# A change to a kernel

A Trainium2 kernel in raw Bass. Each change is traced through the code before it is run; then its result is given, and at the end why.

## The inputs

From the reference program:

~~~python
kernel_name = 'mk_adaln_d1_jaxref_r8_8dd2cb'
~~~

The reference program's inputs, by name, type and shape:

~~~text
L0_attn_feature: float32 [32, 256, 128]
L0_attn_wq_w: float32 [128, 128]
L0_attn_wq_b: float32 [128]
L0_attn_w2_w: float32 [128]
L0_attn_w2_b: float32 [1]
L0_attn_ln_g: float32 [128]
L0_attn_ln_b: float32 [128]
L0_ffn_router_w: float32 [128, 8]
L0_ffn_router_b: float32 [8]
L0_ffn_W1: float32 [8, 128, 512]
L0_ffn_b1: float32 [8, 512]
L0_ffn_W2: float32 [8, 512, 128]
L0_ffn_b2: float32 [8, 128]
L0_c: float32 [32, 128]
L0_wmod: float32 [128, 768]
~~~

## The kernel

This version passes the check below. Parts that the changes do not touch are left out, as marked.

~~~python
from contextlib import ExitStack
import concourse.bass as bass
from concourse import mybir
F32 = mybir.dt.float32
I32 = mybir.dt.int32
U32 = mybir.dt.uint32
ALU = mybir.AluOpType
ACT = mybir.ActivationFunctionType
AX = mybir.AxisListType
B, T, D = 32, 256, 128
W = 64
TB = 16
NBLK = T // TB
NSLOT = W // TB
G, GB = 4, B // 4
E, F = 8, 512
FC = F // 128
TOK = B * TB
NTOK = B * T
NROWT = NBLK * G
NSCAN = NBLK - NSLOT
LN_EPS = 1e-5
NFIRST = B // 4
MASKED = -1e37
TAKEN = -3e38
Q32 = 32
BY_QUADRANT = [g * GB + b8 for b8 in range(GB) for g in range(G)]
BY_QUADRANT_KEYS = [(g * GB + b8, k) for b8 in range(GB) for k in range(2) for g in range(G)]
CHUNKS = ((0, 6, 56), (6, 4, 42), (10, 3, 32), (13, 3, 32))
TILE0 = [sum(c[2] for c in CHUNKS[:n]) for n in range(len(CHUNKS))]
NTILES = sum(c[2] for c in CHUNKS)
MAXB = max(c[1] for c in CHUNKS)
MAXR = G * MAXB
MAXT = max(c[2] for c in CHUNKS)
RING = 8
LEAD = 5
for _blk0, _nb, _nt in CHUNKS:
    assert _nt >= 2 * G * _nb + E - 1
SEGMENTS = ((0, 3, None, 0, None), (3, 7, 0, 14, None), (7, 10, 1, 14, 0), (10, 12, 2, 16, 1))
TAIL = ((3, 32, (10, 11, 12)),)
TICKS = 21
STEP0 = 2
NEXT_Q = STEP0 + 8
STREAMS = {}
# ... lines 45 to 61 left out
def ring_uses(k, q):
    return (k - q + RING - 1) // RING
OUT, HIDDEN, RELU, OUTPUT, DONE = 1, 2, 3, 4, 5
def packed(k):
    return min(k // 2, 8)
CHUNK_USES = {}
WORD0, PACK = {}, {}
NWORDS = _streams()
def adaln_block_kernel(nc, feature, wq_w, wq_b, w2_w, w2_b, ln_g, ln_b, router_w, router_b,
                       W1, b1, W2, b2, c, wmod, out):
    h2_dram = nc.dram_tensor("h2_dram", [NTOK, D], F32, kind="Internal").ap()
    y_dram = nc.dram_tensor("y_dram", [1 + 2 * NTOK + 128 * NTILES + RING, D], F32, kind="Internal").ap()
    with ExitStack() as ctx:
        def sb(name, shape, dtype=F32):
            return ctx.enter_context(nc.sbuf_tensor(name, shape, dtype))
        def sem(name):
            return ctx.enter_context(nc.semaphore(name))
        ps_h = ctx.enter_context(nc.psum_tensor("ps_h", [128, 2, 512], F32))
        ps_y = ctx.enter_context(nc.psum_tensor("ps_y", [128, 512], F32))
        ps_x = ctx.enter_context(nc.psum_tensor("ps_x", [128, 512], F32))
        ps_wide = ctx.enter_context(nc.psum_tensor("ps_wide", [128, 1024], F32))
        ps_scan = ctx.enter_context(nc.psum_tensor("ps_scan", [128, 512], F32))
        ps_epi = ctx.enter_context(nc.psum_tensor("ps_epi", [128, 512], F32))
        x_sb = sb("x_sb", [128, NBLK, G, D])
        h_T = sb("h_T", [128, NBLK, TOK])
        w1_sb = sb("w1_sb", [128, E, F + FC])
        w2_sb = sb("w2_sb", [128, E, FC, D])
        ring_rows = sb("ring_rows", [128, 2, GB, D])
        ring_T = sb("ring_T", [128, B, W])
        q_blk = sb("q_blk", [128, B, Q32])
        score = sb("score", [128, GB, W])
        prob = score
        o_rows = sb("o_rows", [128, GB, D])
        s_T = sb("s_T", [128, GB, 2, Q32])
        r_pad = sb("r_pad", [128, TB + 1, Q32])
        cross = sb("cross", [128, TB + 1, Q32])
        prod = sb("prod", [128, TB + 1, TB])
        wgt = sb("wgt", [128, TB, TB])
        coef = sb("coef", [128, Q32, Q32])
        v_rows = sb("v_rows", [128, GB, D])
        prob_T = sb("prob_T", [128, GB, 2, Q32])
        mask = sb("mask", [128, NSLOT, W])
        below = sb("below", [128, TB])
        diag = sb("diag", [128, TB])
        unit = sb("unit", [128, 2 * TB - 1])
        ident = sb("ident", [128, 128])
        small = sb("small", [128, 16 * TB])
        m_score, m_old, z_part, z_zero, m_rel = (small[:, 8 * k:8 * k + 8] for k in range(5))
        neg_max = small[:, 64:64 + TB]
        z_new, z_inv = small[:, 136:137], small[:, 144:145]
        tmp_r = sb("tmp_r", [128, TB, GB])
        tmp_d = sb("tmp_d", [128, TB, GB])
        col = sb("col", [128, TB + 1])
        gate_T = sb("gate_T", [128, 512])
# ... lines 116 to 250 left out
        s_sT = sem("s_sT")
# ... lines 252 to 257 left out
        s_o_ps = sem("s_o_ps")
        s_o = sem("s_o")
        s_r_ps = sem("s_r_ps")
        s_r = sem("s_r")
        s_cross = sem("s_cross")
        s_max = sem("s_max")
        s_e = sem("s_e")
        s_prod = sem("s_prod")
        s_sum = sem("s_sum")
        s_zsum = sem("s_zsum")
        s_zinv = sem("s_zinv")
        s_col = sem("s_col")
        s_row = sem("s_row")
        s_coef = sem("s_coef")
        s_v_ps = sem("s_v_ps")
        s_v = sem("s_v")
        s_vT_ps = sem("s_vT_ps")
        s_vT = sem("s_vT")
        s_ring = sem("s_ring")
        s_h2a = sem("s_h2a")
        s_h2r = sem("s_h2r")
        s_h2st = sem("s_h2st")
        s_h2ps = sem("s_h2ps")
        s_h2 = sem("s_h2")
        s_route = sem("s_route")
        s_pick = sem("s_pick")
        s_rank = sem("s_rank")
        s_hi = sem("s_hi")
        s_oh = sem("s_oh")
# ... lines 287 to 302 left out
        def wait_apart(eng, semaphore, value):
            value = value if isinstance(value, int) else eng.snap(value)
            eng.wait_ge(s_const, 1)
            eng.wait_ge(semaphore, value)
        def load_rows(eng, n):
            eng.dma_start(rows_in[n % 4], feature[4 * n:4 * (n + 1)].rearrange("b (h p) d -> p (b h) d", p=128)
                          ).then_inc(s_x2[n % 4], 16)
        def norm_banks(n):
            return (ps_x, ps_y) if n % 2 == 0 else (ps_scan, ps_epi)
        @block.sync
        def _(sp):
# ... lines 314 to 321 left out
            sp.dma_start(w2b_col[:, :], w2_b.rearrange("(d a) -> d a", a=1).to_broadcast([128, 1])
                         ).then_inc(s_attn_w, 16)
            sp.dma_start(lng_bc, ln_g.rearrange("(a d) -> a d", a=1).to_broadcast([128, D])).then_inc(s_attn_w, 16)
            sp.dma_start(lnb_bc, ln_b.rearrange("(a d) -> a d", a=1).to_broadcast([128, D])).then_inc(s_attn_w, 16)
            sp.dma_start(rw_sb[:, :], router_w).then_inc(s_router, 16)
            sp.dma_start(rb_sb[:, :], router_b.rearrange("(a e) -> a e", a=1).to_broadcast([128, E])
# ... lines 328 to 339 left out
            def store_values(s):
                slot = s % NSLOT
                sp.wait_ge(s_v, 2 * s + 2)
                for g in range(G):
                    row = Q32 * g + TB * (slot % 2)
                    sp.dma_start(ring_rows[row:row + TB, slot // 2, :, :],
                                 v_rows[Q32 * g:Q32 * g + TB, :, :]).then_inc(s_ring, 16)
            def store_h2(blk):
                sp.wait_ge(s_h2r, blk + 1)
                sp.dma_start(h2_dram[TOK * blk:TOK * (blk + 1), :].rearrange("(g p) d -> p g d", p=128),
                             h2_row[:, :, :]).then_inc(s_h2st, 16)
            def load_results(blk):
# ... lines 352 to 360 left out
                for k in range(2):
                    rows = 1 + k * NTOK + TOK * blk
                    sp.dma_start(yc[:, b, k, :, :],
                                 y_dram[rows:rows + TOK, :].rearrange("(g p) d -> p g d", p=128)
                                 ).then_inc(s_yc[b], 16)
            def store_result(blk):
                sp.wait_ge(s_res, blk + 1)
                for g in range(G):
                    sp.dma_start(out[GB * g:GB * (g + 1), TB * blk:TB * (blk + 1), :],
                                 yc[:, blk % 2, 0, g, :]).then_inc(s_out[blk % 2], 16)
            for blk in range(NSLOT - 1):
                store_h2(blk)
            for s0, s1, _, _, comb in SEGMENTS:
                for s in range(s0, s1):
                    first = None if comb is None else CHUNKS[comb][0] + 2 * (s - s0)
                    if first is not None:
                        load_results(first)
                        load_results(first + 1)
                        store_result(first)
                    store_h2(s + NSLOT - 1)
                    if first is not None:
                        store_result(first + 1)
                    store_values(s)
            store_h2(NBLK - 1)
            rest = range(TAIL[0][2][0], NBLK)
            for blk in rest[:2]:
                load_results(blk)
            for blk in rest:
                store_result(blk)
                if blk + 2 in rest:
                    load_results(blk + 2)
            sp.wait_ge(s_ring, 16 * G * NSCAN + ROWS0)
            sp.wait_ge(s_h2st, 16 * NBLK + SEED)
            for b in range(2):
# ... lines 395 to 398 left out
        def _(pool):
            n = [0]
            def order(ins):
                ins.then_inc(s_pool, 1)
                n[0] += 1
                pool.wait_ge(s_pool, n[0])
            order(pool.memset(ident[:, :], 0.0))
            order(pool.affine_select(out=ident[:, :], in_=ident[:, :], compare_op=ALU.not_equal, fill=1.0,
                                     base=0, pattern=[[-1, 128]], channel_multiplier=1))
            pool.sem_inc(s_ident, 1)
            order(pool.memset(mask[:, :, :], 0.0))
            order(pool.memset(below[:, :], 1.0))
            order(pool.memset(diag[:, :], 0.0))
            order(pool.memset(unit[:, :], 0.0))
            order(pool.memset(q_blk[:, :, :], 0.0))
            order(pool.memset(r_pad[:, 0:TB, :], 0.0))
            order(pool.memset(r_pad[:, TB, :], 1.0))
            order(pool.memset(coef[:, :, :], 0.0))
            order(pool.memset(eps_t[:, :], LN_EPS))
            order(pool.memset(mhalf[:, :], -0.5))
            order(pool.memset(minus1[:, :], -1.0))
            for e in range(E):
                order(pool.memset(rank_w[:, e:e + 1], float(E - e)))
            for i in range(8):
                order(pool.memset(pow8[:, i:i + 1], float(8 ** i)))
            pool.wait_ge(s_pool, n[0])
            order(pool.memset(unit[:, TB - 1:TB], 1.0))
            for g in range(G):
                rows = slice(Q32 * g, Q32 * (g + 1))
                order(pool.affine_select(out=below[rows, :], in_=below[rows, :], compare_op=ALU.is_gt, fill=0.0,
                                         base=0, pattern=[[-1, TB]], channel_multiplier=1))
                order(pool.affine_select(out=diag[rows, :], in_=diag[rows, :], compare_op=ALU.not_equal, fill=1.0,
                                         base=0, pattern=[[-1, TB]], channel_multiplier=1))
                for q in range(NSLOT):
                    m = mask[rows, q, TB * q:TB * (q + 1)]
                    order(pool.affine_select(out=m, in_=m, compare_op=ALU.is_ge, fill=MASKED,
                                             base=0, pattern=[[1, TB]], channel_multiplier=-1))
# ... lines 436 to 486 left out
            def scatter(key, n):
                _, k, _, tile0, _ = STREAMS[key]
                q = n % k % RING
                pool.wait_ge(s_yo, tile0 + n + 1 + SEED2)
                pool.indirect_dma_start(y_dram, bass.IndirectOffsetOnAxis(give_row[:, tile0 + n:tile0 + n + 1], 0),
                                        y_out[:, q, :], None).then_inc(s_give[q], 16)
            def begin(key):
                pool.wait_ge(s_tabs, STREAMS[key][0] + 1)
                blk0, nb, _ = CHUNKS[STREAMS[key][0]]
                pool.wait_ge(s_h2st, 16 * (blk0 + nb) + SEED)
                for n in range(LEAD):
                    gather(key, n)
            def body(blk, key, it):
                k, times = STREAMS[key][1:3] if key else (0, 0)
                for t in range(TICKS if blk is not None else k + DONE + 1):
                    if blk is not None and t == 1:
                        rstd_of(2 * blk + 1)
                    if blk is not None and t == EPI_NORM - 1:
                        rstd_of(2 * blk + 2)
                    if t < k and it * k + t + LEAD < k * times:
                        gather(key, it * k + t + LEAD)
                    if 0 <= t - DONE < k:
                        scatter(key, it * k + t - DONE)
# ... lines 510 to 522 left out
        def _(act):
# ... lines 524 to 541 left out
            def tanh_values(blk, slot, done):
                wait_apart(act, s_yT, blk + SEED)
                wait_apart(act, s_vT, done)
                act.activation(gate_T[:, :].rearrange("p (b t) -> p b t", t=TB),
                               ring_T[:, :, bass.ds(slot * TB, TB)], ACT.Tanh).then_inc(s_tanh, 1)
            def scale_attn(blk):
                act.wait_ge(s_rs, 2 * blk + 1)
                for g in range(G):
                    m = act.activation(z_sb[:, g, :], ps_epi[:, D * g:D * (g + 1)], ACT.Identity,
                                       scale=rstd[:, g:g + 1], bias=nmr[:, g:g + 1])
                m.then_inc(s_z, 1)
            def normalise(blk, g):
                if g == 0:
                    wait_apart(act, s_rs, 2 * blk + 2)
                act.activation(z_sb[:, g, :], x_sb[:, blk, g, :], ACT.Identity,
                               scale=rstd[:, g:g + 1], bias=nmr[:, g:g + 1]).then_inc(s_xn, 1)
            def h2_cols(blk):
                act.wait_ge(s_h2ps, blk + 1)
                act.activation(h2_T[:, :], ps_epi[:, :], ACT.Copy).then_inc(s_h2, 1)
            def top_exp(blk):
                act.wait_ge(s_rt, blk * N_RT + RT_DTOP)
                act.activation(etop, dtop, ACT.Exp).then_inc(s_etop, 1)
            def queries_out(s):
                act.wait_ge(s_q_ps, s + 1)
                act.activation(q_blk[:, :, 0:TB], ps_scan[:, :].rearrange("p (b t) -> p b t", t=TB), ACT.Identity,
                               scale=w2_col[:, 0:1], bias=wqb_w2[:, 0:1]).then_inc(s_q, 1)
            def window_exp(s):
                act.wait_ge(s_cen, s + 1)
                act.activation(prob[:, :, :], score[:, :, :], ACT.Exp).then_inc(s_p, 1)
            def zero_exp(s):
                act.activation(z_zero, m_old, ACT.Exp, scale=-1.0, bias=w2b_col[:, 0:1]).then_inc(s_ez, 1)
            def old_rows(s):
                act.wait_ge(s_o_ps, s + 1 + SEED)
                act.activation(o_rows[:, :, :], ps_wide[:, :].rearrange("p (b d) -> p b d", d=D),
                               ACT.Copy).then_inc(s_o, 1)
            def values_out(s, half):
                act.wait_ge(s_v_ps, 2 * s + 1 + half)
                if half == 0:
                    act.wait_ge(s_ring, 16 * G * s + ROWS0)
                act.activation(v_rows[:, 4 * half:4 * half + 4, :],
                               ps_wide[:, 512 * half:512 * (half + 1)].rearrange("p (b d) -> p b d", d=D),
                               ACT.Copy).then_inc(s_v, 1)
            def step_exp(s, j):
                act.wait_ge(s_max, s * TB + j + 1)
                act.activation(wgt[:, j, 0:j + 1], cross[:, 0:j + 1, j], ACT.Exp,
                               bias=neg_max[:, j:j + 1]).then_inc(s_e, 1)
            def tile_cols(n, i):
                act.wait_ge(s_xTp, n + i + 1)
                act.wait_ge(s_h1, n + i + 1)
                act.activation(x_T[:, i % 2, :], ps_x[:, 0:128], ACT.Copy).then_inc(s_xT, 1)
            def relu(n, i, f):
                if f == 0:
                    act.wait_ge(s_h1, n + i + 1 + SEED2)
                    act.wait_ge(s_y, n + i + 1)
                m = act.activation(hid[:, i % 2, f, :], ps_h[:, i % 2, 128 * f:128 * (f + 1)], ACT.Relu,
                                   bias=w1_cur[:, i % 3, F + f:F + f + 1])
                if f == FC - 1:
                    m.then_inc(s_hid, 1)
            def tile_out(n, i, used):
                act.wait_ge(s_y, n + i + 1 + SEED2)
                act.wait_ge(s_give[i % RING], 16 * used + 16)
                act.activation(y_out[:, i % RING, :], ps_y[:, 0:128], ACT.Copy).then_inc(s_yo, 1)
            def body(s, blk, done, scan, key, it, n):
                k = STREAMS[key][1] if key else 0
                for t in range(TICKS if blk is not None else k + DONE + 1):
                    if blk is not None and t == 0:
                        tanh_values(blk, blk % NSLOT, done)
                    if scan:
                        if t == 0:
                            window_exp(s)
                            zero_exp(s)
                        if STEP0 <= t < STEP0 + TB:
                            step_exp(s, t - STEP0)
                    i = t - DONE
                    if 0 <= i < k:
                        tile_out(n, i, STREAMS[key][4][i % RING] + it * ring_uses(k, i % RING) + i // RING)
                    if scan:
                        if t == STEP0 + 2:
                            old_rows(s)
                        if t == NEXT_Q:
                            queries_out(s + 1)
                        if t == STEP0 + TB:
                            values_out(s, 0)
                            values_out(s, 1)
                    if blk is not None:
                        if t == 1:
                            scale_attn(blk)
                        if EPI_NORM <= t < EPI_NORM + G:
                            normalise(blk, t - EPI_NORM)
                        if t == EPI_LOGITS:
                            h2_cols(blk)
                        if t == STEP0 + TB:
                            top_exp(blk)
                    if 0 <= t - OUT < k:
                        tile_cols(n, t - OUT)
                    if 0 <= t - RELU < k:
                        for f in range(FC):
                            relu(n, t - RELU, f)
# ... lines 640 to 652 left out
        def _(pe):
# ... lines 654 to 656 left out
            pe.transpose(ps_epi[:, B:B + E * FC], b1_rows, ident[0:E * FC, 0:E * FC])
            pe.transpose(ps_epi[:, 0:B], c_silu, ident[0:B, 0:B]).then_inc(s_ct, 1)
            pe.wait_ge(s_pro, PRO_CT)
            for n, k in enumerate((0, 1)):
# ... lines 661 to 669 left out
            def transpose_groups(dst, src, sem_done):
                for g in range(G):
                    m = pe.transpose(dst[:, 128 * g:128 * (g + 1)], src[:, 128 * g:128 * (g + 1)], ident[:, :])
                m.then_inc(sem_done, 1)
# ... lines 674 to 683 left out
            for half in range(2):
                if half:
                    pe.wait_ge(s_ring, 1)
                else:
                    pe.wait_ge(s_vT, SEED2)
                    pe.wait_ge(s_pro, PRO_GATES)
                for b in range(B):
# ... lines 691 to 694 left out
            def y_to_rows(blk):
                pe.wait_ge(s_yT, blk + 1 + SEED)
                transpose_groups(ps_epi, y_T, s_ytok)
            def h2_to_cols(blk):
                pe.wait_ge(s_h2r, blk + 1)
                for g in range(G):
                    m = pe.transpose(ps_epi[:, 128 * g:128 * (g + 1)], h2_row[:, g, :], ident[:, :])
                m.then_inc(s_h2ps, 1)
            def logits(blk):
                pe.wait_ge(s_h2, blk + 1)
                for g in range(G):
                    m = pe.matmul(ps_epi[:, E * g:E * (g + 1)], h2_T[:, 128 * g:128 * (g + 1)], rw_sb[:, :],
                                  start=True, stop=True)
                m.then_inc(s_lg, 1)
            def queries(s):
                pe.wait_ge(s_r, s * N_R + SEED)
                pe.matmul(ps_scan[:, :], wq_sb[:, :], h_T[:, (s + NSLOT) % NBLK, :], start=True,
                          stop=True).then_inc(s_q_ps, 1)
            def scores(s):
                pe.wait_ge(s_q, s + 1)
                wait_apart(pe, s_vT, 2 * s + SEED2)
                for b in BY_QUADRANT:
                    g, b8 = b // GB, b % GB
                    m = pe.matmul(ps_wide[Q32 * g:Q32 * (g + 1), W * b8:W * (b8 + 1)], q_blk[:, b, :],
                                  ring_T[:, b, :], start=True, stop=True)
                m.then_inc(s_s_ps, 1)
            def cross_scores(s):
                wait_apart(pe, s_sT, s + 1)
                wait_apart(pe, s_pT, s + 1)
                for b, k in BY_QUADRANT_KEYS:
                        g, b8 = b // GB, b % GB
                        quad = slice(Q32 * g, Q32 * (g + 1))
                        m = pe.matmul(ps_scan[quad, TB * b8:TB * (b8 + 1)], s_T[quad, b8, k, :],
                                      prob_T[quad, b8, k, 0:TB], start=(k == 0), stop=(k == 1))
                m.then_inc(s_r_ps, 1)
            def weigh_old(s):
                for b, k in BY_QUADRANT_KEYS:
                        g, b8 = b // GB, b % GB
                        quad = slice(Q32 * g, Q32 * (g + 1))
                        m = pe.matmul(ps_wide[quad, D * b8:D * (b8 + 1)], prob_T[quad, b8, k, :],
                                      ring_rows[quad, k, b8, :], start=(k == 0), stop=(k == 1))
                m.then_inc(s_o_ps, 1)
            def values(s, half):
                wait_apart(pe, s_coef, s + 1)
                pe.wait_ge(s_o, s + 1)
                for b8 in range(4 * half, 4 * half + 4):
                    for g in range(G):
                        rows = slice(Q32 * g, Q32 * g + TB)
                        m = pe.matmul(ps_wide[Q32 * g:Q32 * (g + 1), D * b8:D * (b8 + 1)], coef[rows, :, b8],
                                      o_rows[rows, b8, :], start=True, stop=True)
                m.then_inc(s_v_ps, 1)
            def values_to_cols(s, half):
                pe.wait_ge(s_v, 2 * s + 1 + half)
                for b8 in range(4 * half, 4 * half + 4):
                    m = pe.transpose(ps_wide[:, 128 * b8:128 * (b8 + 1)], v_rows[:, b8, :], ident[:, :])
                m.then_inc(s_vT_ps, 1)
            def route(n):
                blk0, nb, nt = CHUNKS[n]
                t0, nr = G * blk0, G * nb
                pe.wait_ge(s_pick, n + 1)
                pe.matmul(ps_epi[:, 0:E * nr], lower[:, :], pick[:, 0:nr, :], start=True, stop=True)
                pe.matmul(ps_epi[:, 256:256 + E * nr], ones[:, :], pick[:, 0:nr, :], start=True,
                          stop=True).then_inc(s_rank, 1)
                for m in range(2 * t0, 2 * (t0 + nr)):
                    q, c, r = m // 4, m // 2 % 2, m % 2
                    pe.wait_ge(s_oh, q + 1)
                    pe.matmul(ps_epi[:, 0:nt], oh_lo[q % 2][:, c, r, :], oh_hi[q % 2][:, c, r, 0:nt],
                              start=(m == 2 * t0), stop=(m == 2 * (t0 + nr) - 1)).then_inc(s_tab, 1)
                pe.wait_ge(s_tabs, n + 1)
            def tile_transpose(n, i, used):
                pe.wait_ge(s_xg[i % RING], 16 * used + 16)
                pe.wait_ge(s_xT, n + i + 1)
                pe.transpose(ps_x[:, 0:128], xg[:, i % RING, :], ident[:, :]).then_inc(s_xTp, 1)
            def tile_hidden(n, i):
                pe.wait_ge(s_xT, n + i + 1 + SEED)
# ... lines 770 to 775 left out
            def tile_output(n, i, e):
                pe.wait_ge(s_hid, n + i + 1 + SEED2)
                pe.wait_ge(s_yo, n + i + SEED2)
                for f in range(FC):
                    pe.matmul(ps_y[:, 0:128], hid[:, i % 2, f, :], w2_sb[:, e, f, :], start=(f == 0), stop=False)
                pe.matmul(ps_y[:, 0:128], ones[0:1, :], b2_sb[0:1, e, :], start=False, stop=True).then_inc(s_y, 1)
            pe.wait_ge(s_attn_w, 16 * 6)
            pe.wait_ge(s_router, 16 * 3)
            pe.wait_ge(s_w1, 16)
            pe.wait_ge(s_w2, 16 * E)
            def body(s, blk, scan, key, it, n):
                k = STREAMS[key][1] if key else 0
                m = packed(k)
                words = [pe.value_load(experts[0:1, bass.ds(it * (k // m) + WORD0[key] + w, 1)], min_val=0,
                                       max_val=8 ** m - 1) for w in range(k // m)] if k else []
                for t in range(TICKS if blk is not None else k + DONE + 1):
                    if scan:
                        if t == 0:
                            scores(s)
                            pe.wait_ge(s_ring, 16 * G * s + ROWS0)
                        if t == 1:
                            cross_scores(s)
                            weigh_old(s)
                        if t == NEXT_Q:
                            queries(s + 1)
                        if t == STEP0 + TB:
                            for half in range(2):
                                values(s, half)
                            for half in range(2):
                                values_to_cols(s, half)
                    if blk is not None:
                        if t == 0:
                            y_to_rows(blk)
                        if t == EPI_COLS:
                            h2_to_cols(blk)
                        if t == EPI_LOGITS:
                            logits(blk)
                    i = t - HIDDEN
                    if 0 <= i < k:
                        tile_hidden(n, i)
                    i = t - OUTPUT
                    if 0 <= i < k:
                        tile_output(n, i, words[i // m] // 8 ** (i % m) % 8)
                    if t < k:
                        tile_transpose(n, t, STREAMS[key][4][t % RING] + it * ring_uses(k, t % RING) + t // RING)
            queries(0)
            with pe.Fori(0, NSLOT - 1) as blk:
                body(None, blk, False, None, 0, 0)
            for n, (s0, s1, chunk, k, _) in enumerate(SEGMENTS):
                key = ("seg", n) if chunk is not None else None
                with pe.Fori(s0, s1) as s:
                    tile = s * k + (STREAMS[key][3] - s0 * k) if key else 0
                    body(s, s + NSLOT - 1, True, key, s - s0, tile)
                if n < len(CHUNKS) - 1:
                    route(n)
            body(None, NBLK - 1, False, None, 0, 0)
# ... lines 832 to 836 left out
        def _(dve):
            n = [0]
            def order(ins):
                ins.then_inc(s_pro, 1)
                n[0] += 1
                dve.wait_ge(s_pro, n[0])
# ... lines 843 to 877 left out
            def first_scale(k):
                dve.wait_ge(s_rstd1, 2 * k + 2)
                for i in range(8):
                    n_th = 8 * k + i
                    m = dve.tensor_scalar(rows_in[k % 4][:, i, :], rows_in[k % 4][:, i, :], mv_all[:, n_th, 0:1],
                                          rstd_all[:, n_th:n_th + 1], ALU.subtract, ALU.mult)
                m.then_inc(s_xn1, 1)
            first_stats(0)
            first_stats(1)
            def clip(dst, src):
                order(dve.tensor_copy(ga_sb, src))
                order(dve.scalar_tensor_tensor(ga_abs, ga_sb, -1.0, ga_sb, ALU.mult, ALU.max))
                order(dve.tensor_scalar(ga_abs, ga_abs, 0.25, None, ALU.max))
                order(dve.tensor_scalar(ga_sgn, ga_sb, 0.0, 2.0, ALU.is_ge, ALU.mult))
                order(dve.scalar_tensor_tensor(dst, ga_sgn, -1.0, ga_abs, ALU.add, ALU.mult))
# ... lines 893 to 910 left out
            for q in range(NSLOT):
                m = dve.tensor_copy(ring_T[:, :, TB * q:TB * (q + 1)],
                                    h_T[:, q, :].rearrange("p (b t) -> p b t", t=TB))
            m.then_inc(s_vT, 1)
            dve.sem_inc(s_vT, 1)
            for half in range(2):
                dve.wait_ge(s_rows_ps, half + 1)
                dve.tensor_copy(ring_rows[:, half, :, :], ps_wide[:, :].rearrange("p (b d) -> p b d", d=D)
                                ).then_inc(s_ring, 1)
            by_batch = "p (b t) -> p b t"
            def gate_h(blk):
                dve.wait_ge(s_tanh, blk + 1)
                dve.scalar_tensor_tensor(y_T[:, :], gate_T[:, :], 1.0, h_T[:, blk, :], ALU.add,
                                         ALU.mult).then_inc(s_yT, 1)
# ... lines 925 to 932 left out
            def stats_attn(blk):
                dve.wait_ge(s_ytok, blk + 1)
                norm_stats(lambda g: ps_epi[:, D * g:D * (g + 1)], blk + 1)
# ... lines 936 to 965 left out
            def over_e(v):
                return v.unsqueeze(2).to_broadcast([128, G, E])
            def over_g(v):
                return v.unsqueeze(1).to_broadcast([128, G, E])
            def route_a(blk):
                k = [0]
                def step(ins):
                    ins.then_inc(s_rt, 1)
                    k[0] += 1
                    dve.wait_ge(s_rt, blk * N_RT + k[0])
                dve.wait_ge(s_lg, blk + 1)
                step(dve.tensor_tensor(logit, ps_epi[:, 0:G * E].rearrange("p (g e) -> p g e", e=E),
                                       over_g(rb_sb[:, :]), ALU.add))
                hots = [hot[:, bass.ds(blk * G, G), :] for hot in (hot1, hot2)]
                for lg, eq, key, hot, top, arg in ((logit, eq1, key1, hots[0], top1, arg1),
                                                   (logit2, eq2, key2, hots[1], top2, arg2)):
                    if lg is logit2:
                        step(dve.scalar_tensor_tensor(logit2, hots[0], TAKEN, logit, ALU.mult, ALU.add))
                    step(dve.tensor_reduce(top, lg, AX.X, ALU.max))
                    step(dve.tensor_tensor(eq, lg, over_e(top), ALU.is_equal))
                    step(dve.tensor_tensor(key, eq, over_g(rank_w[:, :]), ALU.mult))
                    step(dve.tensor_reduce(arg, key, AX.X, ALU.max))
                    step(dve.tensor_tensor(hot, over_g(rank_w[:, :]), over_e(arg), ALU.is_equal))
                ins = dve.tensor_tensor(dtop, top2, top1, ALU.subtract)
                ins.then_inc(s_rt, 1)
                assert k[0] + 1 == RT_DTOP
            def route_b(blk):
                k = [RT_DTOP]
                def step(ins, last=False):
                    ins.then_inc(s_rt, 1)
                    k[0] += 1
                    if not last:
                        dve.wait_ge(s_rt, blk * N_RT + k[0])
                dve.wait_ge(s_etop, blk + 1)
                step(dve.tensor_scalar(dsum[:, :], etop, 1.0, None, ALU.add))
                step(dve.reciprocal(g1_all[:, bass.ds(blk * G, G)], dsum[:, :]))
                step(dve.tensor_tensor(g2_all[:, bass.ds(blk * G, G)], etop, g1_all[:, bass.ds(blk * G, G)],
                                       ALU.mult), last=True)
                assert k[0] == N_RT
            n_route = [0]
            def route(n):
# ... lines 1007 to 1011 left out
                def step(ins):
                    ins.then_inc(s_route, 1)
                    n_route[0] += 1
                    dve.wait_ge(s_route, n_route[0])
                dve.wait_ge(s_rt, N_RT * (blk0 + nb))
                dve.tensor_tensor(pick[:, 0:nr, :], hot1[:, rows, :], hot2[:, rows, :], ALU.add).then_inc(s_pick, 1)
                dve.wait_ge(s_rank, n + 1)
                rank = ps_epi[:, 0:E * nr].rearrange("p (r e) -> p r e", e=E)
# ... lines 1020 to 1041 left out
                step(dve.tensor_copy(hi_f[:, :, rows], part_i[:, 1, :, 0:nr]))
                dve.wait_ge(s_ring, 16 * G * SEGMENTS[n][1] + ROWS0)
                for q in range(t0 // 2, (t0 + nr) // 2):
                    two, h = slice(2 * q, 2 * q + 2), q % 2
# ... lines 1046 to 1079 left out
            def tile_weights(n, i, e):
                wait_apart(dve, s_hid, n + (i if i >= 3 else SEED2))
                dve.tensor_copy(w1_cur[:, i % 3, :], w1_sb[:, e, :]).then_inc(s_w1c, 1)
            def combine(i, blk, b, half):
                g = i % G
                y1, y2 = yc[:, b, 0, g, :], yc[:, b, 1, g, :]
                if i == 0:
                    dve.wait_ge(s_yc[b], 32 * half + 32)
                if i >= G:
                    dve.wait_ge(s_cmb, 15 * blk + i - G + 1)
# ... lines 1090 to 1092 left out
                    dve.scalar_tensor_tensor(y1, y2, g2_all[:, bass.ds(blk * G + g, 1)], y1, ALU.mult,
                                             ALU.add).then_inc(s_cmb, 1)
                elif i < 3 * G:
                    dve.tensor_tensor(y1, y1, g_ffn[:, g, :], ALU.mult).then_inc(s_cmb, 1)
                else:
                    m = dve.tensor_tensor(y1, y1, x_sb[:, blk, g, :], ALU.add)
                    m.then_inc(s_cmb if i < 4 * G - 1 else s_res, 1)
            def window_max(s):
                dve.wait_ge(s_s_ps, s + 1)
                dve.scalar_tensor_tensor(score[:, :, :], ps_wide[:, 0:512].rearrange("p (b k) -> p b k", k=W),
                                         w2b_col[:, 0:1],
                                         mask[:, s % NSLOT, :].unsqueeze(1).to_broadcast([128, GB, W]),
                                         ALU.add, ALU.add).then_inc(s_sm, 1)
                dve.wait_ge(s_sm, s * N_SM + 1)
                dve.tensor_reduce(m_score, score[:, :, :], AX.X, ALU.max).then_inc(s_sm, 1)
                dve.wait_ge(s_sm, s * N_SM + 2)
                dve.tensor_scalar(m_old, m_score, w2b_col[:, 0:1], None, ALU.max).then_inc(s_sm, 1)
                dve.wait_ge(s_sm, s * N_SM + 3)
                dve.tensor_tensor(score[:, :, :], score[:, :, :], m_old.unsqueeze(2).to_broadcast([128, GB, W]),
                                  ALU.subtract).then_inc(s_cen, 1)
                dve.transpose(s_T[:, :, :, :].rearrange("p b k i -> p (b k) i"),
                              ps_wide[:, 0:512].rearrange("p (n c) -> p n c", c=Q32)).then_inc(s_sT, 1)
            def window_sum(s):
                dve.wait_ge(s_p, s + SEED + 1)
                dve.wait_ge(s_o_ps, s + SEED)
                dve.transpose(prob_T[:, :, :, :].rearrange("p b k i -> p (b k) i"),
                              prob[:, :, :].rearrange("p b (k c) -> p (b k) c", c=Q32)).then_inc(s_pT, 1)
                dve.tensor_scalar(m_rel, m_old, w2b_col[:, 0:1], None, ALU.subtract).then_inc(s_sm, 1)
                dve.wait_ge(s_sm, s * N_SM + 4)
                dve.tensor_tensor(tmp_d[:, :, :], diag[:, :].unsqueeze(2).to_broadcast([128, TB, GB]),
                                  m_rel.unsqueeze(1).to_broadcast([128, TB, GB]), ALU.mult).then_inc(s_sm, 1)
                dve.tensor_reduce(z_part, prob[:, :, :], AX.X, ALU.add).then_inc(s_sm, 1)
                dve.wait_ge(s_sm, s * N_SM + 6)
                dve.wait_ge(s_ez, s + 1)
                dve.tensor_tensor(r_pad[:, TB, 0:GB], z_part, z_zero, ALU.add).then_inc(s_sm, 1)
            def build_system(s):
                dve.wait_ge(s_r_ps, s + 1)
                r_v = ps_scan[:, 0:GB * TB].rearrange("p (b j) -> p j b", j=TB)
                dve.tensor_tensor(tmp_r[:, :, :], r_v, below[:, :].unsqueeze(2).to_broadcast([128, TB, GB]),
                                  ALU.mult).then_inc(s_r, 1)
                dve.wait_ge(s_r, s * N_R + SEED + 1)
                dve.wait_ge(s_sm, (s + 1) * N_SM)
                dve.tensor_tensor(r_pad[:, 0:TB, 0:GB], tmp_r[:, :, :], tmp_d[:, :, :], ALU.add).then_inc(s_r, 1)
                dve.wait_ge(s_r, s * N_R + SEED + 2)
                dve.transpose(cross[:, :, :], r_pad[:, :, :]).then_inc(s_r, 1)
                dve.wait_ge(s_r, s * N_R + SEED + 3)
                dve.tensor_copy(cross[:, 0:TB, TB], cross[:, TB, 0:TB]).then_inc(s_cross, 1)
            def step_max(s, j):
                if j == 0:
                    dve.wait_ge(s_cross, s + 1)
                else:
                    dve.wait_ge(s_col, s * TB + j)
                dve.tensor_reduce(neg_max[:, j:j + 1], cross[:, 0:j + 1, j], AX.X, ALU.max,
                                  negate=True).then_inc(s_max, 1)
            def step_mix(s, j, place):
                dve.wait_ge(s_e, s * TB + j + 1)
                if j:
                    dve.wait_ge(s_row, s * TB + j)
                dve.tensor_tensor(prod[:, :, 0:j + 1], cross[:, 0:j + 1, 0:TB + 1].rearrange("p l i -> p i l"),
                                  wgt[:, j, 0:j + 1].unsqueeze(1).to_broadcast([128, TB + 1, j + 1]),
                                  ALU.mult).then_inc(s_prod, 1)
                place(4 * j + 1)
# ... lines 1155 to 1159 left out
                place(4 * j + 2)
                dve.wait_ge(s_zinv, s * TB + j + 1)
                dve.tensor_scalar(cross[:, j, 0:TB + 1], col[:, :], z_inv, None, ALU.mult).then_inc(s_col, 1)
                place(4 * j + 3)
            def step_row(s, j):
                dve.scalar_tensor_tensor(cross[:, 0:j + 1, j], wgt[:, j, 0:j + 1], z_inv,
                                         unit[:, TB - 1 - j:TB], ALU.mult, ALU.mult).then_inc(s_row, 1)
            def coefficients(s):
                dve.wait_ge(s_row, s * TB + TB)
                dve.transpose(coef[:, 0:TB, :], cross[:, 0:TB, :]).then_inc(s_coef, 1)
            def values_cols(s, half):
                wait_apart(dve, s_vT_ps, 2 * s + 1 + half)
                dve.tensor_copy(ring_T[:, :, bass.ds((s % NSLOT) * TB, TB)].rearrange(
                                    "p (g b) t -> p g b t", g=G)[:, :, 4 * half:4 * half + 4, :],
                                ps_wide[:, 512 * half:512 * (half + 1)].rearrange(
                                    "p (b g t) -> p g b t", g=G, t=Q32)[:, :, :, 0:TB]).then_inc(s_vT, 1)
            dve.wait_ge(s_router, 16 * 3)
            dve.wait_ge(s_w1, 16)
            dve.wait_ge(s_const, 1)
            dve.wait_ge(s_shift, 1)
            def body(s, blk, scan, key, it, n, comb):
                k = STREAMS[key][1] if key else 0
                m = packed(k)
                words = [dve.value_load(experts[0:1, bass.ds(it * (k // m) + WORD0[key] + w, 1)], min_val=0,
                                        max_val=8 ** m - 1) for w in range(k // m)] if k else []
                def place(p):
                    if blk is not None and p < 4 * TB:
                        epilogue(p, blk)
                    if p % 2 and p // 32 < len(comb):
                        combine(p % 32 // 2, *comb[p // 32])
                for t in range(TICKS if blk is not None else k + DONE):
                    j = t - STEP0
                    if blk is not None and t == 0:
                        gate_h(blk)
                    if scan and t == 0:
                        window_max(s)
                    if scan and t == 1:
                        window_sum(s)
                    if blk is not None and t == 1:
                        stats_attn(blk)
                    if scan and t == 1:
                        build_system(s)
                    if scan and 0 <= j < TB:
                        step_max(s, j)
                        if j:
                            step_row(s, j - 1)
                        if 0 <= t - OUT < k:
                            i = t - OUT
                            tile_weights(n, i, words[i // m] // 8 ** (i % m) % 8)
                        place(4 * j)
                        step_mix(s, j, place)
                    elif j >= 0 and not scan:
                        for p in range(4):
                            place(4 * j + p)
                    if scan and j == TB:
                        dve.wait_ge(s_col, s * TB + TB)
                        step_row(s, TB - 1)
                        coefficients(s)
                    if blk is not None and j == TB:
                        route_a(blk)
                    if scan and j == TB:
                        values_cols(s, 0)
                        values_cols(s, 1)
                    if blk is not None and j == TB:
                        route_b(blk)
                    i = t - OUT
                    if 0 <= i < k and not (scan and 0 <= j < TB):
                        tile_weights(n, i, words[i // m] // 8 ** (i % m) % 8)
            with dve.Fori(0, NSLOT - 1) as blk:
                body(None, blk, False, None, 0, 0, ())
            for n, (s0, s1, chunk, k, comb) in enumerate(SEGMENTS):
                key = ("seg", n) if chunk is not None else None
                with dve.Fori(s0, s1) as s:
                    tile = s * k + (STREAMS[key][3] - s0 * k) if key else 0
                    pair = ()
                    if comb is not None:
                        first = CHUNKS[comb][0]
                        assert first % 2 == 0
                        pair = [(s * 2 + (first - 2 * s0 + b), b, s + (first // 2 - s0)) for b in range(2)]
                    body(s, s + NSLOT - 1, True, key, s - s0, tile, pair)
                if n < len(CHUNKS) - 1:
                    route(n)
# ... lines 1242 to 1249 left out
SEED = 1
SEED2 = 2
ROWS0 = 2
PRO_SILU, PRO_CT, PRO_GATES = 3, 4, 19
RT_DTOP, N_RT = 13, 16
N_SM, N_R = 7, 3
EPI_NORM = STEP0 + 8
EPI_COLS = STEP0 + 14
EPI_LOGITS = STEP0 + 15
P_SCALE, P_RES, P_STATS, P_AGGR, P_MOD, P_SHIFT = 0, 8, 16, 24, 40, 48
_INS = ['L0_attn_feature', 'L0_attn_wq_w', 'L0_attn_wq_b', 'L0_attn_w2_w', 'L0_attn_w2_b', 'L0_attn_ln_g',
        'L0_attn_ln_b', 'L0_ffn_router_w', 'L0_ffn_router_b', 'L0_ffn_W1', 'L0_ffn_b1', 'L0_ffn_W2',
        'L0_ffn_b2', 'L0_c', 'L0_wmod']
_OUTS = [((32, 256, 128), 'float32')]
def kernel(**inputs):
# ... lines 1265 to 1270 left out
    for name in _INS:
        a = _np.ascontiguousarray(inputs[name])
        arrays[f"in_{name}_dram"] = a
        args.append(nc.dram_tensor(f"in_{name}_dram", a.shape, _mybir.dt.from_np(a.dtype), kind="ExternalInput").ap())
    for i, (shape, dtype) in enumerate(_OUTS):
        dt = _mybir.dt.from_np(_np.dtype(dtype))
        args.append(nc.dram_tensor(f"out_{i}_dram", shape, dt, kind="ExternalOutput").ap())
# ... lines 1278 to 1282 left out
~~~

## The check

Each version is built for the chip and then run in the instruction-level simulator with its race detector on. The run must end, and the outputs must be finite and agree with the reference within bounds. A version can fail by a data race, a semaphore race, a deadlock, NaN or inf, wrong values, a read of memory that it has not written, or a refusal by the build. The simulator fills memory that was never written with NaN and refuses most reads of bytes that still belong to an earlier tile.

## Change 1, to the kernel above

~~~diff
--- before.py
+++ after.py
@@ -274,6 +274,7 @@
         s_vT_ps = sem("s_vT_ps")
         s_vT = sem("s_vT")
         s_ring = sem("s_ring")
+        s_rows = sem("s_rows")
         s_h2a = sem("s_h2a")
         s_h2r = sem("s_h2r")
         s_h2st = sem("s_h2st")
@@ -368,6 +369,10 @@
                 for g in range(G):
                     sp.dma_start(out[GB * g:GB * (g + 1), TB * blk:TB * (blk + 1), :],
                                  yc[:, blk % 2, 0, g, :]).then_inc(s_out[blk % 2], 16)
+            def rows_stored(blocks):
+                sp.wait_ge(s_ring, 16 * G * blocks + ROWS0)
+                sp.sem_inc(s_rows, 1)
+            rows_stored(0)
             for blk in range(NSLOT - 1):
                 store_h2(blk)
             for s0, s1, _, _, comb in SEGMENTS:
@@ -381,6 +386,7 @@
                     if first is not None:
                         store_result(first + 1)
                     store_values(s)
+                    rows_stored(s + 1)
             store_h2(NBLK - 1)
             rest = range(TAIL[0][2][0], NBLK)
             for blk in rest[:2]:
@@ -579,7 +585,7 @@
                 if half == 0:
                     act.wait_ge(s_ring, 16 * G * s + ROWS0)
                 act.activation(v_rows[:, 4 * half:4 * half + 4, :],
-                               ps_wide[:, 512 * half:512 * (half + 1)].rearrange("p (b d) -> p b d", d=D),
+                               ps_wide[:, 512 * (1 - half):512 * (2 - half)].rearrange("p (b d) -> p b d", d=D),
                                ACT.Copy).then_inc(s_v, 1)
             def step_exp(s, j):
                 act.wait_ge(s_max, s * TB + j + 1)
@@ -715,7 +721,7 @@
                 wait_apart(pe, s_vT, 2 * s + SEED2)
                 for b in BY_QUADRANT:
                     g, b8 = b // GB, b % GB
-                    m = pe.matmul(ps_wide[Q32 * g:Q32 * (g + 1), W * b8:W * (b8 + 1)], q_blk[:, b, :],
+                    m = pe.matmul(ps_scan[Q32 * g:Q32 * (g + 1), W * b8:W * (b8 + 1)], q_blk[:, b, :],
                                   ring_T[:, b, :], start=True, stop=True)
                 m.then_inc(s_s_ps, 1)
             def cross_scores(s):
@@ -728,26 +734,32 @@
                                       prob_T[quad, b8, k, 0:TB], start=(k == 0), stop=(k == 1))
                 m.then_inc(s_r_ps, 1)
             def weigh_old(s):
+                wait_apart(pe, s_rows, s + 1)
                 for b, k in BY_QUADRANT_KEYS:
                         g, b8 = b // GB, b % GB
                         quad = slice(Q32 * g, Q32 * (g + 1))
                         m = pe.matmul(ps_wide[quad, D * b8:D * (b8 + 1)], prob_T[quad, b8, k, :],
                                       ring_rows[quad, k, b8, :], start=(k == 0), stop=(k == 1))
                 m.then_inc(s_o_ps, 1)
-            def values(s, half):
+            def values_cols(s):
                 wait_apart(pe, s_coef, s + 1)
                 pe.wait_ge(s_o, s + 1)
+                for half in range(2):
+                    for b8 in range(4 * half, 4 * half + 4):
+                        for g in range(G):
+                            rows, b = slice(Q32 * g, Q32 * g + TB), g * GB + b8
+                            m = pe.matmul(ps_wide[:, TB * b:TB * (b + 1)], o_rows[rows, b8, :],
+                                          coef[rows, 0:TB, b8], start=True, stop=True)
+                    m.then_inc(s_vT_ps, 1)
+            def values_rows(s, half):
+                if half:
+                    wait_apart(pe, s_vT, 2 * s + 2 + SEED2)
                 for b8 in range(4 * half, 4 * half + 4):
                     for g in range(G):
-                        rows = slice(Q32 * g, Q32 * g + TB)
-                        m = pe.matmul(ps_wide[Q32 * g:Q32 * (g + 1), D * b8:D * (b8 + 1)], coef[rows, :, b8],
+                        rows, at = slice(Q32 * g, Q32 * g + TB), D * ((b8 + 4) % 8)
+                        m = pe.matmul(ps_wide[Q32 * g:Q32 * (g + 1), at:at + D], coef[rows, :, b8],
                                       o_rows[rows, b8, :], start=True, stop=True)
                 m.then_inc(s_v_ps, 1)
-            def values_to_cols(s, half):
-                pe.wait_ge(s_v, 2 * s + 1 + half)
-                for b8 in range(4 * half, 4 * half + 4):
-                    m = pe.transpose(ps_wide[:, 128 * b8:128 * (b8 + 1)], v_rows[:, b8, :], ident[:, :])
-                m.then_inc(s_vT_ps, 1)
             def route(n):
                 blk0, nb, nt = CHUNKS[n]
                 t0, nr = G * blk0, G * nb
@@ -790,19 +802,16 @@
                                        max_val=8 ** m - 1) for w in range(k // m)] if k else []
                 for t in range(TICKS if blk is not None else k + DONE + 1):
                     if scan:
-                        if t == 0:
-                            scores(s)
-                            pe.wait_ge(s_ring, 16 * G * s + ROWS0)
                         if t == 1:
                             cross_scores(s)
                             weigh_old(s)
                         if t == NEXT_Q:
                             queries(s + 1)
                         if t == STEP0 + TB:
-                            for half in range(2):
-                                values(s, half)
-                            for half in range(2):
-                                values_to_cols(s, half)
+                            values_cols(s)
+                            values_rows(s, 0)
+                            scores(s + 1)
+                            values_rows(s, 1)
                     if blk is not None:
                         if t == 0:
                             y_to_rows(blk)
@@ -819,6 +828,7 @@
                     if t < k:
                         tile_transpose(n, t, STREAMS[key][4][t % RING] + it * ring_uses(k, t % RING) + t // RING)
             queries(0)
+            scores(0)
             with pe.Fori(0, NSLOT - 1) as blk:
                 body(None, blk, False, None, 0, 0)
             for n, (s0, s1, chunk, k, _) in enumerate(SEGMENTS):
@@ -1099,7 +1109,7 @@
                     m.then_inc(s_cmb if i < 4 * G - 1 else s_res, 1)
             def window_max(s):
                 dve.wait_ge(s_s_ps, s + 1)
-                dve.scalar_tensor_tensor(score[:, :, :], ps_wide[:, 0:512].rearrange("p (b k) -> p b k", k=W),
+                dve.scalar_tensor_tensor(score[:, :, :], ps_scan[:, :].rearrange("p (b k) -> p b k", k=W),
                                          w2b_col[:, 0:1],
                                          mask[:, s % NSLOT, :].unsqueeze(1).to_broadcast([128, GB, W]),
                                          ALU.add, ALU.add).then_inc(s_sm, 1)
@@ -1111,7 +1121,7 @@
                 dve.tensor_tensor(score[:, :, :], score[:, :, :], m_old.unsqueeze(2).to_broadcast([128, GB, W]),
                                   ALU.subtract).then_inc(s_cen, 1)
                 dve.transpose(s_T[:, :, :, :].rearrange("p b k i -> p (b k) i"),
-                              ps_wide[:, 0:512].rearrange("p (n c) -> p n c", c=Q32)).then_inc(s_sT, 1)
+                              ps_scan[:, :].rearrange("p (n c) -> p n c", c=Q32)).then_inc(s_sT, 1)
             def window_sum(s):
                 dve.wait_ge(s_p, s + SEED + 1)
                 dve.wait_ge(s_o_ps, s + SEED)
@@ -1169,10 +1179,11 @@
                 dve.transpose(coef[:, 0:TB, :], cross[:, 0:TB, :]).then_inc(s_coef, 1)
             def values_cols(s, half):
                 wait_apart(dve, s_vT_ps, 2 * s + 1 + half)
+                some = slice(4 * half, 4 * half + 4)
                 dve.tensor_copy(ring_T[:, :, bass.ds((s % NSLOT) * TB, TB)].rearrange(
-                                    "p (g b) t -> p g b t", g=G)[:, :, 4 * half:4 * half + 4, :],
-                                ps_wide[:, 512 * half:512 * (half + 1)].rearrange(
-                                    "p (b g t) -> p g b t", g=G, t=Q32)[:, :, :, 0:TB]).then_inc(s_vT, 1)
+                                    "p (g b) t -> p g b t", g=G)[:, :, some, :],
+                                ps_wide[:, 0:512].rearrange("p (g b t) -> p g b t", g=G, t=TB)[:, :, some, :]
+                                ).then_inc(s_vT, 1)
             dve.wait_ge(s_router, 16 * 3)
             dve.wait_ge(s_w1, 16)
             dve.wait_ge(s_const, 1)
@@ -1215,11 +1226,11 @@
                         dve.wait_ge(s_col, s * TB + TB)
                         step_row(s, TB - 1)
                         coefficients(s)
-                    if blk is not None and j == TB:
-                        route_a(blk)
                     if scan and j == TB:
                         values_cols(s, 0)
                         values_cols(s, 1)
+                    if blk is not None and j == TB:
+                        route_a(blk)
                     if blk is not None and j == TB:
                         route_b(blk)
                     i = t - OUT
~~~

### Trace

1. Hunks in order.
 - New semaphore `s_rows`.
 - SP gains `rows_stored(blocks)`, called with 0 before the first `store_h2`, and with `s + 1` after each `store_values(s)`.
 - ACT `values_out` swaps halves: half 0 reads `ps_wide` columns 512:1024, half 1 reads 0:512.
 - PE `scores` writes `ps_scan` instead of `ps_wide[0:512]`.
 - PE `weigh_old` waits on `s_rows`. `values` and `values_to_cols` become `values_cols` (direct transposed product into `ps_wide[0:512]`) and `values_rows` (halves swapped).
 - PE body: `scores` and the `s_ring` wait leave t == 0; `scores(s + 1)` sits between `values_rows(s, 0)` and `values_rows(s, 1)`; `scores(0)` follows `queries(0)`.
 - DVE `window_max` reads `ps_scan`; DVE `values_cols` reads `ps_wide[:, 0:512]` for both halves, and is called before `route_a`.

2. `s_rows`. `rows_stored(0)` waits for `s_ring` >= 2, given by the two DVE copies into `ring_rows`, then makes `s_rows` 1. `weigh_old(0)` waits for 1. For s = 5, SP has passed `s_ring` >= 64*5 + 2 = 322, after `store_values(4)`, and `s_rows` is 6, which `wait_apart(pe, s_rows, s + 1)` asks for. For s = 11 the wait is 12, given after `store_values(10)`. The full multiple of 16 per DMA is awaited, so the rows have landed. No later store can add to the count early: SP issues all of them itself. Closed.

3. Does `rows_stored(0)` block SP before something the DVE copies need? What follows it in SP is `store_h2`, whose source comes from the block epilogue. The input loads printed come before it. Nothing printed closes a cycle.

4. `ps_scan` over a step. `scores(s)` fills it; `window_max(s)` reads it twice, ending in `s_sT`. `cross_scores(s)` overwrites 0:128 after `wait_apart(pe, s_sT, s + 1)`. `build_system(s)` reads those and raises `s_r` to 3(s+1)+1. `queries(s + 1)` waits `s_r` >= (s+1)*3 + 1, so the reader is finished. `queries_out(s + 1)` reads it, and `scores(s + 1)` begins with `pe.wait_ge(s_q, s + 2)`. Every overwrite follows its reader. A [32, 64] output times eight batches is 512 columns, one bank.

5. Inputs of the early scores. `ring_T` for s + 1 needs both `values_cols(s)` halves: `wait_apart(pe, s_vT, 2*(s+1) + 2)` is 2s + 4; the start value is 2 and each step adds 2. For s = 0 that is 4 after step 0. The next write into `ring_T`, in DVE `values_cols(s + 1)`, follows `window_max(s + 1)`, which waited for `s_s_ps` >= s + 2. The last trip calls `scores(12)`: `s_q` >= 13 comes from `queries_out(12)`, called at ACT's s = 11; `s_vT` >= 26 is reached. Its unused product harms nothing.

6. `scores(0)` before the three unscanned blocks needs `s_q` >= 1, from `queries_out(0)`. That call is in a left-out part of ACT, so its place relative to ACT's first loop cannot be traced; the verdict does not rest on it.

7. The transposed product. The old row result was out[i, d] = sum over k of coef[k, i, b8] * o_rows[k, b8, d]. The new call has stationary `o_rows[rows, b8, :]` [16, 128] and moving `coef[rows, 0:TB, b8]` [16, 16], so out[d, i] is the transpose. It goes to columns 16*b with b = 8g + b8. DVE reads these as "p (g b t)", g = 4, t = 16, slice `some` of b. For g = 2, b8 = 5, b = 21, columns 336:352, and both sides agree. The values are right in arithmetic.

8. Row halves. `values_rows(s, 0)`: b8 = 0..3 gives `at` = 512, 640, 768, 896, bank 1. ACT half 0 reads 512:1024. `values_rows(s, 1)`: b8 = 4..7 gives 0..384, bank 0, read by ACT half 1. Overwriting bank 0 waits for `s_vT` >= 2s + 4, after both DVE copies; overwriting bank 1 follows `s_o`. Closed.

9. `weigh_old(s)` overwrites both banks of `ps_wide`. `s_rows` >= s + 1 implies the DMA stores of s - 1, hence `s_v` >= 2s, hence both ACT reads. `scores(s)` already waited for the DVE reads. Closed, and for s = 0 the prologue copies are covered by `s_ring` >= 2.

10. Does anything keep DVE's first copy apart from PE's second half in `values_cols`? PE runs `for half in range(2):` with 16 matmuls each and `m.then_inc(s_vT_ps, 1)` after each, with no wait between the halves. All 32 outputs lie in columns 0:512 of `ps_wide`: 512 fp32 is 2 KiB, bank 0. Each output spans all 128 partitions, so all four quadrants. DVE half 0 waits only `s_vT_ps` >= 2s + 1. At s = 0 that is 1, which the sixteenth matmul gives; DVE then reads bank 0 columns for b8 = 0..3 while PE writes columns for b8 = 4..7 (64:128, 192:256 and so on) in the same bank. The bytes are disjoint, the bank and quadrants are not. The Trainium skill's page "PSUM — Partial Sum Buffer" states that a TensorE write and a VectorE read in one bank × quadrant collide even at disjoint columns, raise an error and give the reader wrong data.

11. Was this kept apart before? The old `values_to_cols` wrote half 0 in columns 0:512 and half 1 in 512:1024, two banks, so DVE's half 0 read had bank 0 alone. The new layout puts both halves in one bank while keeping the half-way increment. Moving DVE `values_cols` ahead of `route_a` leaves DVE directly at the wait, so overlap is the expected schedule as well as a permitted one.

12. A second question on the same matmuls: g = 0..3 contract partitions 32g:32g+16, four row tiles, each writing all 128 output partitions of bank 0 back to back. The old call wrote quadrant g only from row tile g. "PSUM — Partial Sum Buffer" says different row tiles may not access one bank at the same time and that overlapping writes collide. These outputs are 16 columns wide, above the 4 columns at which the error was measured. Issue on one queue puts no wait between them.

13. DVE order. `values_cols` now precedes `route_a`. ACT `values_out(s, 1)` needs `s_v_ps` 2s + 2, which needs `s_vT` 2s + 4, given before `route_a`; `top_exp` follows it and `route_b` follows that. `logits` is issued at t = 17, before PE's t = 18 work. No cycle appears.

14. Weighing: counts, values and waits close, apart from the hidden place of `queries_out(0)`. The first fault met is at step s = 0, t = 18: PE half 1 writes bank 0 of `ps_wide` unordered with DVE's half 0 read, and row tiles share that bank too. The expected outcome is a PSUM bank conflict. The remaining doubt is whether the detector judges by bank or only by bytes.

Verdict before the run: it fails with a data race (chance of passing: 24 in 100).

### Result

The version failed with a data race.

~~~text
PsumBankConflict: PSUM bank conflict (core 0): PE WRITE(ps_wide) and the earlier PE WRITE(ps_wide) both use PSUM bank 4, partitions 0-31, and nothing orders them: the earlier instruction is PE instruction #359 and engine PE is only synchronized with PE instructions through #354. PSUM collision: two Tensor Engine matmuls from different row tiles (stationary operands at SBUF partitions 0 and 32, tiling mode 32x128) write the same PSUM bank quadrant (partitions 0-127 and 0-127) without ordering. The PE array runs different row tiles of one tiling mode concurrently; on trn2 this is NRT error 1004 (PSUM_COLLISION) at 4 or more fp32 columns per matmul and silently wrong sums at 1-2 columns.
Prior Instruction I-4499 :  PE Matmult wait:S[s_o]>=R[PE_tmp_4337] out=[dt.float32@ps_wide_set:[[1024, 128], [1, 16]]] in=[dt.float32@coef_set:[[1024, 16], [32, 16]], dt.float32@o_rows_set:[[1024, 16], [1, 128]]] start_tensor_calc=True stop_tensor_calc=True tile_size=(32, 128) tile_position=(0, 0) 
Current Instruction I-4500 :  PE Matmult out=[dt.float32@ps_wide_set+128:[[1024, 128], [1, 16]]] in=[dt.float32@coef_set+32768:[[1024, 16], [32, 16]], dt.float32@o_rows_set+32768:[[1024, 16], [1, 128]]] start_tensor_calc=True stop_tensor_calc=True tile_size=(32, 128) tile_position=(32, 0) 
~~~

## Trying a fix

Step 12 found this fault: I-4499 and I-4500 are the g = 0 and g = 1 matmuls of PE `values_cols`, row tiles 0 and 32, both in bank 4. This repair orders the row tiles; DVE's half-way read, found in step 10, then needs all four awaited.

~~~diff
--- before.py
+++ after.py
@@ -745,10 +745,11 @@
                 wait_apart(pe, s_coef, s + 1)
                 pe.wait_ge(s_o, s + 1)
-                for half in range(2):
-                    for b8 in range(4 * half, 4 * half + 4):
-                        for g in range(G):
-                            rows, b = slice(Q32 * g, Q32 * g + TB), g * GB + b8
-                            m = pe.matmul(ps_wide[:, TB * b:TB * (b + 1)], o_rows[rows, b8, :],
-                                          coef[rows, 0:TB, b8], start=True, stop=True)
+                for g in range(G):
+                    if g:
+                        pe.wait_ge(s_vT_ps, G * s + g)
+                    for b8 in range(GB):
+                        rows, b = slice(Q32 * g, Q32 * g + TB), g * GB + b8
+                        m = pe.matmul(ps_wide[:, TB * b:TB * (b + 1)], o_rows[rows, b8, :],
+                                      coef[rows, 0:TB, b8], start=True, stop=True)
                     m.then_inc(s_vT_ps, 1)
             def values_rows(s, half):
@@ -1179,5 +1180,5 @@
                 dve.transpose(coef[:, 0:TB, :], cross[:, 0:TB, :]).then_inc(s_coef, 1)
             def values_cols(s, half):
-                wait_apart(dve, s_vT_ps, 2 * s + 1 + half)
+                wait_apart(dve, s_vT_ps, G * s + G)
                 some = slice(4 * half, 4 * half + 4)
                 dve.tensor_copy(ring_T[:, :, bass.ds((s % NSLOT) * TB, TB)].rearrange(
~~~

Eight matmuls of one row tile now run together, and PE waits for the last of them before the next row tile writes bank 4. DVE waits for `G * s + G`, so both copies follow all 32 writes. The count of `s_vT_ps` rises from two to four a step; a left-out wait on it would break, which is unlikely. A later fault of the early scores may still have been hidden, but steps 4, 5, 8 and 9 close their buffers. Chance of passing: 84 in 100.

The patched version passed the check.

The pass confirms that the waits between row tiles, together with the later DVE wait, clear both bank conflicts; neither edit was run alone, and the patched version was not run on a chip. This cures the fault: each row tile now finishes before the next writes the bank. It gives up the hand-over by halves, so DVE's first copy can no longer start before the last product. The forecast's remark on a left-out wait on `s_vT_ps` was a guess.

## Why change 1 failed

The deciding rule, from the message and from the PSUM page of the Trainium skill, is that different row tiles of one tiling mode may not write one bank × quadrant unordered, even at disjoint columns; queue order alone does not suffice. Before the change, `ps_wide[Q32 * g:Q32 * (g + 1), ...]` gave each row tile its own quadrant. A chip would be harmed: these outputs have 16 columns, and from 4 upwards the collision is error 1004.

The trace in hindsight. The forecast of a bank conflict was right, and step 12 reached the reported cause. Step 14 misranks: "The first fault met is" PE half 1 against DVE's half 0 read, but the row tiles already collide at the first two matmuls of half 0, before any `s_vT_ps` increment. Step 10's conflict holds in the code as a second fault, which no message reported; the patched version lacks it, since both DVE copies wait for all four row tiles. Step 14's doubt whether the detector judges by bank is settled for writes of different row tiles: disjoint columns were refused. Step 6 left `queries_out(0)` open; the pass shows that `scores(0)` does not block there.

To carry over. When matmuls run from different row tiles, with operands that start in different 32-partition groups, check whether any two of them write a common quadrant of one PSUM bank with only queue order between them, even at disjoint columns. Widening each output from one quadrant to all 128 partitions can bring this about.
